# A change to a kernel

A Trainium2 kernel in raw Bass. Each change is traced through the code before it is run; then its result is given, and at the end why.

## The inputs

From the reference program:

~~~python
kernel_name = 'mk_decoder_preln_d4_seqx_r4_55d34e'
~~~

The reference program's inputs, by name, type and shape:

~~~text
x: float32 [8, 100, 256]
ctx_1024: float32 [8, 361, 256]
ctxb_2048x8: float32 [8, 361, 8]
mask_Bx1x1xS2_if1: int32 [8, 1, 1, 361]
mask_BxSxS2_bk0: bool [8, 100, 361]
L0_attn_w_q: float32 [16, 64, 256]
L0_attn_w_k: float32 [16, 64, 256]
L0_attn_w_v: float32 [16, 64, 256]
L0_attn_w_o: float32 [1024, 256]
L0_xattn_Wq: float32 [256, 256]
L0_xattn_bq: float32 [256]
L0_xattn_Wk: float32 [256, 256]
L0_xattn_bk: float32 [256]
L0_xattn_Wv: float32 [256, 256]
L0_xattn_bv: float32 [256]
L0_xattn_Wo: float32 [256, 256]
L0_xattn_bo: float32 [256]
L0_ffn_Ws1: float32 [256, 128]
L0_ffn_Ws2: float32 [128, 256]
L0_ffn_W1: float32 [8, 256, 128]
L0_ffn_W2: float32 [8, 128, 256]
L0_ffn_Wr: float32 [256, 8]
L1_attn_Wq: float32 [256, 256]
L1_attn_bq: float32 [256]
L1_attn_Wk: float32 [256, 256]
L1_attn_bk: float32 [256]
L1_attn_Wv: float32 [256, 256]
L1_attn_bv: float32 [256]
L1_attn_Wo: float32 [256, 256]
L1_attn_bo: float32 [256]
L1_xattn_Wq: float32 [256, 256]
L1_xattn_bq: float32 [256]
L1_xattn_Wk: float32 [256, 256]
L1_xattn_bk: float32 [256]
L1_xattn_Wv: float32 [256, 256]
L1_xattn_bv: float32 [256]
L1_xattn_Wo: float32 [256, 256]
L1_xattn_bo: float32 [256]
L1_ffn_gate_w: float32 [256, 8]
L1_ffn_gate_b: float32 [8]
L1_ffn_w1: float32 [8, 256, 1024]
L1_ffn_b1: float32 [8, 1024]
L1_ffn_w2: float32 [8, 1024, 256]
L1_ffn_b2: float32 [8, 256]
L1_ffn_ws1: float32 [256, 1024]
L1_ffn_bs1: float32 [1024]
L1_ffn_ws2: float32 [1024, 256]
L1_ffn_bs2: float32 [256]
L2_attn_delta: float32 [256, 2, 1]
L2_attn_alpha: float32 [256, 2, 1]
L2_attn_beta: float32 [256, 2, 1]
L2_attn_gamma: float32 [256, 2]
L2_attn_omega: float32 [256]
L2_xattn_Wq: float32 [256, 256]
L2_xattn_Wkv: float32 [512, 256]
L2_xattn_Wout: float32 [256, 256]
L2_ffn_Wr: float32 [8, 256]
L2_ffn_W1: float32 [8, 256, 1024]
L2_ffn_W2: float32 [8, 1024, 256]
L3_attn_q_c: float32 [64, 256]
L3_attn_beta: float32 [16]
L3_attn_Wq: float32 [256, 256]
L3_attn_bq: float32 [256]
L3_attn_Wk: float32 [256, 256]
L3_attn_bk: float32 [256]
L3_attn_Wv: float32 [256, 256]
L3_attn_bv: float32 [256]
L3_attn_Wo: float32 [256, 256]
L3_attn_bo: float32 [256]
L3_xattn_Wq: float32 [256, 256]
L3_xattn_Wk: float32 [256, 256]
L3_xattn_Wv: float32 [256, 256]
L3_xattn_Wo: float32 [256, 256]
L3_xattn_bo: float32 [256]
L3_ffn_Wg: float32 [256, 256]
L3_ffn_bg: float32 [256]
L3_ffn_We: float32 [8, 256, 256]
L3_ffn_be: float32 [8, 256]
~~~

## The kernel

This version passes the check below. Parts that the changes do not touch are left out, as marked.

~~~python
from contextlib import ExitStack
import numpy as np
import concourse.bass as bass
from concourse import mybir
B, S, E = 8, 100, 256
P = 128
KC = E // P
SKV = 361
CH = 121
NCH = 3
PADKV = CH * NCH
LAST = SKV - CH * (NCH - 1)
# ... lines 13 to 23 left out
class Net:
    def __init__(self, nc, ctx, dram):
        self.nc, self.ctx, self.dram = nc, ctx, dram
        self.x = ctx.enter_context(nc.sbuf_tensor("x", [S, B, E], F32))
        self.ident = ctx.enter_context(nc.sbuf_tensor("ident", [P, P], F32))
# ... lines 29 to 32 left out
        self.wide = ctx.enter_context(nc.psum_tensor("wide", [P, 4, 512], F32))
# ... lines 34 to 37 left out
    def sem(self, name):
        self.sems.append(self.nc.alloc_semaphore(name=name))
# ... lines 40 to 49 left out
def load_weights(sp, net, pairs, loaded):
    for tile, source in pairs:
        sp.dma_start(tile, source).then_inc(loaded, 16)
    return 16 * len(pairs)
# ... lines 54 to 79 left out
class Context:
# ... lines 81 to 84 left out
    def load(self, sp, net, which=(0, 1, 2)):
# ... lines 86 to 88 left out
    def wait(self, engine, b):
        for (b0, _), loaded in zip(self.parts, self.loaded):
            if b0 == b:
                engine.wait_ge(loaded, 16)
# ... lines 93 to 96 left out
class Ahead:
# ... lines 98 to 100 left out
        self.net = net
# ... lines 102 to 107 left out
    def bank(self, u):
# ... lines 109 to 111 left out
    def project(self, pe, what, u):
        kind, b, i = what
        bank, ctxt = self.bank(u), self.net.context.tile
        if kind == "k":
            for k in range(KC):
                last = pe.matmul(bank[:, 0:SKV], self.wk[:, k, i * P:(i + 1) * P], ctxt[:, b, k, :], start=k == 0, stop=k == KC - 1)
            return last
        for c in range(*self.V_PARTS[i]):
            at = (c - self.V_PARTS[i][0]) * E
            rows = self.rows_of(c)
            for k in range(KC):
                last = pe.matmul(bank[0:rows, at:at + E], ctxt[:, b, k, c * CH:c * CH + rows], self.wv[:, k, :], start=k == 0, stop=k == KC - 1)
        return last
    def copy(self, act, what, u):
        kind, b, i = what
        bank = self.bank(u)
# ... lines 128 to 132 left out
class Given:
    def __init__(self, net, ctx, name):
        self.kd = ctx.enter_context(net.nc.sbuf_tensor(name + "_kd", [P, B, KC, PADKV], F32))
        self.v1 = ctx.enter_context(net.nc.sbuf_tensor(name + "_v1", [CH, B, NCH, 16 * 17 + 32 - 17], F32))
# ... lines 137 to 145 left out
def l0_attn(net):
    nc, dram = net.nc, net.dram
    H, D = 16, 64
    HD = H * D
    MC = HD // P
    PAIRS = B // 2
    OCTETS = 2 * B
    PS = 2 * S
    J = MC // 2
    HALF = HD // 2
    order = [("xt", 0, 0)]
    order += [(w, 0, i) for w in "qk" for i in (0, 1)]
    early, late = {}, {}
    for o in range(OCTETS):
        pair, at = divmod(o, 4)
# ... lines 161 to 178 left out
    unit = {what: u for u, what in enumerate(order)}
    RING = 3
    with ExitStack() as ctx:
        def sb(name, shape, dt=F32):
            return ctx.enter_context(nc.sbuf_tensor("l0a_" + name, shape, dt))
# ... lines 184 to 188 left out
        qt, kt = sb("qt", [P, 2, MC, PS]), sb("kt", [P, 2, MC, PS])
# ... lines 190 to 194 left out
        pt = sb("pt", [S, 2, 2, J, S])
        yt = sb("yt", [P, 2, MC, S])
        sem = {n: net.sem("l0a_" + n) for n in (
            "x0_loaded", "x1_loaded", "ident_loaded", "qk0_loaded", "qk1_loaded", "causal_loaded", "wv_loaded", "wo_loaded",
            "var_ready", "std_ready", "xn_ready", "unit_psum", "unit0_free", "unit1_free", "unit2_free",
            "s_psum", "s_taken", "s_ready", "e_ready", "p_ready", "pt_psum", "pt_ready", "y_psum", "y_ready")}
        unit_free = [sem[f"unit{i}_free"] for i in range(RING)]
# ... lines 202 to 204 left out
            engine.wait_ge(sem["unit_psum"], unit[what] + 1)
        def wait_read(engine, what):
            engine.wait_ge(unit_free[unit[what] % RING], unit[what] // RING + 1)
        with nc.Block() as block:
# ... lines 209 to 211 left out
                sp.dma_start(net.ident[:], dram["ident"]).then_inc(sem["ident_loaded"], 16)
# ... lines 213 to 222 left out
            def _(pe):
                def project(what):
# ... lines 225 to 232 left out
                        pe.wait_ge(sem["xn_ready"], n + 1)
# ... lines 234 to 260 left out
                    last.then_inc(sem["unit_psum"], 1)
                def score(o):
# ... lines 263 to 269 left out
                    cols = slice(b % 2 * S, (b % 2 + 1) * S)
# ... lines 271 to 371 left out
                pool.wait_ge(sem["xn_ready"], 1)
                pool.memset(net.tiles.kt[:], -1.0)
            @block.vector
            def _(dve):
                def shift(o):
# ... lines 377 to 395 left out
                    last.then_inc(sem["xn_ready"], 1)
# ... lines 397 to 432 left out
def cross_attn16(net, name, rope=False, biases=False, key_mask=False, gate=False, fresh=False):
    nc, dram = net.nc, net.dram
    H, D, V, Q = 16, 16, 32, 4
    W = D + 1
    NQ = H // Q
    QUADS = B * NQ
    SCALE = D ** -0.5
    R = 32
    MASKED = -2.0 ** 100
    TURN = (2, 3, 0, 1)
# ... lines 443 to 449 stand in the diff
    with ExitStack() as ctx:
        def sb(n, shape, dt=F32):
            return ctx.enter_context(nc.sbuf_tensor(name + "_" + n, shape, dt))
        wk, wv, wq, wo = (None if fresh and n in ("wk", "wv") else sb(n, [P, KC, E]) for n in ("wk", "wv", "wq", "wo"))
        kd = net.given.kd if fresh else sb("kd", [P, B, KC, PADKV])
        both = sb("both", [P, 2 * B * KC * S])
        xt = both[:, 0:B * KC * S].rearrange("p (k b s) -> p k b s", k=KC, b=B)
        qt = both[:, B * KC * S:2 * B * KC * S].rearrange("p (b k s) -> p b k s", k=KC, b=B)
        sums = both[:].rearrange("p (b g s) -> p b g s", b=B, g=NQ)
        if biases:
            bq, bk = sb("bq", [P, KC]), sb("bk", [P, KC])
            bv = sb("bv", [P, KC] if rope else [P, E])
        if gate:
# ... lines 463 to 469 stand in the diff
            maskrow = sb("maskrow", [B, KC, PADKV])
            dram_mask = nc.dram_tensor(name + "_mask", (B, KC, PADKV), F32).ap()
# ... lines 472 to 480 stand in the diff
        mx = sb("mx", [S, 2, P])
# ... lines 482 to 484 left out
        delta = sb("delta", [S, 2, E])
# ... lines 486 to 492 stand in the diff
            "back_psum", "y_ready", "yt_psum", "yt_ready", "out_psum", "out_done")}
        unit_free = [sem[f"unit{i}_free"] for i in range(4)]
# ... lines 495 to 500 left out
        wide = net.wide
        scored = (net.turned[:, 0, :], net.turned[:, 1, :], net.summed[:, 0, :], net.summed[:, 1, :])
# ... lines 503 to 519 stand in the diff
        UNITS = len(order)
        def freed(bank):
# ... lines 522 to 529 stand in the diff
            return v_bank[c // 2][0:rows_of(c), b % 2, (c % 2) * E:(c % 2 + 1) * E].rearrange("s (h d) -> s h d", h=H)
        with nc.Block() as block:
            @block.sync
            def _(sp):
# ... lines 534 to 540 stand in the diff
                    load_weights(sp, net, [(wv[:], dram[name + "_wv"])] + ([(bv[:], dram[name + "_bv"] if rope else dram[name + "_bv"].partition_broadcast(P))] if biases else []),
                                 sem["wv_loaded"])
                if key_mask:
                    load_weights(sp, net, [(maskrow[:].bitcast(I32), dram["key_mask"]), (valid[:].bitcast(I32), dram["key_words"].rearrange("p b c -> p (b c)"))], sem["words_loaded"])
                load_weights(sp, net, [(wq[:], dram[name + "_wq"])] + ([(bq[:], dram[name + "_bq"])] if biases else []), sem["wq_loaded"])
                if not fresh:
                    load_weights(sp, net, [(q4[W::R], dram["mask_on" if key_mask else "mask_off"])], sem["row_loaded"])
                load_weights(sp, net, [(wo[:], dram[name + "_wo"])] + ([(bo[:], dram[name + "_bo"].partition_broadcast(S))] if bo is not None else []), sem["wo_loaded"])
                if key_mask:
# ... lines 550 to 552 left out
                    for jj in range(2):
                        sp.dma_start(kt[W::R, jj], dram_mask.partition_broadcast(Q)).then_inc(sem["mask_spread"], 16)
                def spread_queries(half):
                    if fresh and half == 0:
                        sp.wait_ge(sem["q4_clear"], 1)
                    sp.wait_ge(sem["q_ready"], KC * (half + 1))
                    for j in range(0, P // D, 1 if fresh else 2):
                        to = R * (j % Q) + 1
                        sp.dma_start(q4[to:to + D, j // Q, half * HALF:(half + 1) * HALF], qt[j * D:(j + 1) * D, half * HALF:(half + 1) * HALF]).then_inc(q_spread[half], 16)
                def spread_keys(group):
                    b0, b1 = GROUPS[group]
                    if fresh:
                        sp.wait_ge(sem["kt_clear"], b1 // 2)
                    else:
                        sp.wait_ge(sem["kt_clear"], 1)
                        sp.wait_ge(sem["k_ready"], KC * b1)
                    for j in range(0, P // D, 1 if fresh else 2):
                        to = R * (j % Q) + 1
                        sp.dma_start(kt[to:to + D, j // Q, b0:b1], kd[j * D:(j + 1) * D, b0:b1]).then_inc(kt_spread[group], 16)
# ... lines 572 to 577 left out
            def _(pe):
                keep_busy(pe, net, 18 if fresh else 12)
                def project(what):
                    u = unit[what]
                    kind, b, m = what
                    bank = wide[:, u % 4, :]
                    if u >= 4:
                        pe.wait_ge(unit_free[u % 4], u // 4)
                    if kind == "k":
                        for k in range(KC):
                            last = pe.matmul(bank[:, 0:SKV], wk[:, k, m * P:(m + 1) * P], ctxt[:, b, k, :], start=k == 0, stop=k == KC - 1)
                    elif kind == "some":
                        pe.wait_ge(sem["valid_ready"], 1)
                        last = pe.matmul(bank[:, 0:B * NCH], ones[:], valid[:], start=True, stop=True)
                    elif kind == "x":
                        pe.wait_ge(sem["xn_ready"], 2 * b + 2)
# ... lines 594 to 610 stand in the diff
                        pe.wait_ge(v_free, b - 1)
                    for c in range(NCH):
                        bank = v_bank[c // 2][0:rows_of(c), b % 2, (c % 2) * E:(c % 2 + 1) * E]
                        for k in range(KC):
                            last = pe.matmul(bank, ctxt[:, b, k, c * CH:c * CH + rows_of(c)], wv[:, k, :], start=k == 0, stop=k == KC - 1)
# ... lines 616 to 673 left out
                def project_y(b):
# ... lines 675 to 680 left out
                        last = pe.matmul(net.turned[0:S, b % 2, 0:E], yt[:, b % 2, k, :], wo[:, k, :], start=k == 0, stop=k == KC - 1)
# ... lines 682 to 700 stand in the diff
                                project(("some", 0, 0))
                            for a in range(HALF):
# ... lines 703 to 711 stand in the diff
                            for m in range(KC):
                                project(("q", t - 2, m))
                if fresh:
                    for a in range(HALF):
                        project(("x", a, 0))
# ... lines 717 to 722 left out
                for bank in range(4):
                    pe.wait_ge(unit_free[bank], freed(bank))
# ... lines 725 to 757 left out
            def _(act):
                norm_stats_scalar(act, net, sem["var_ready"], sem["std_ready"])
                act.preload_act_table(ACT.Exp)
# ... lines 761 to 769 stand in the diff
                    act.drain().then_inc(sem["k_ready"], 1)
                def turned_x(a):
                    u = unit["x", a, 0]
                    act.wait_ge(sem["unit_psum"], u + 1)
                    act.activation(xt[:, :, 2 * a:2 * a + 2, :], wide[:, u % 4, 0:2 * KC * S].rearrange("p (k c s) -> p k c s", k=KC, c=2),
                                   ACT.Copy).then_inc(unit_free[u % 4], 1)
                    act.drain().then_inc(sem["xt_ready"], 1)
                def values(b):
                    act.wait_ge(sem["v_psum"], b + 1)
                    for c in range(NCH):
                        last = act.activation(values_of(b, c), values_psum(b, c), ACT.Copy)
                    last.then_inc(sem["v_ready"], 1)
                def gated(b):
                    act.wait_ge(sem["v_taken"], b + 1)
# ... lines 784 to 795 stand in the diff
                    if t == 1:
                        if rope:
# ... lines 798 to 810 left out
                def exps(n, turns):
                    for j in turns:
# ... lines 813 to 816 left out
                        act.activation(pt[:, h % 8], scored[j][0:CH, 0:NCH * S].rearrange("s (c t) -> s c t", c=NCH), ACT.Exp).then_inc(sem["p_ready"], 1)
# ... lines 818 to 827 left out
                def take(n):
                    act.wait_ge(sem["w_psum"], n + 1)
# ... lines 830 to 835 stand in the diff
                    if n < QUADS:
# ... lines 837 to 844 left out
            def _(pool):
# ... lines 846 to 860 left out
                if fresh:
                    pool.wait_ge(sem["xn_ready"], B)
                    pool.memset(q4[:], 0.0)
                    pool.drain().then_inc(sem["q4_clear"], 1)
# ... lines 865 to 870 stand in the diff
                        to = R * (j % Q) + 1
                        pool.dma_start(q4[to:to + D, j // Q, half * HALF:(half + 1) * HALF], qt[j * D:(j + 1) * D, half * HALF:(half + 1) * HALF]).then_inc(q_pool[half], 16)
                def spread_keys(group):
                    b0, b1 = GROUPS[group]
                    pool.wait_ge(sem["k_ready"], KC * b1)
# ... lines 876 to 882 stand in the diff
                    spread_queries(1)
# ... lines 884 to 899 stand in the diff
                for b in range(B):
                    dve.bn_aggr(net.moments[:, b, :], net.stats[:, b, :])
                dve.drain()
# ... lines 903 to 911 stand in the diff
                for b in range(B):
                    normalise(dve, net, xn[:, b, :], b).then_inc(sem["xn_ready"], 1)
# ... lines 914 to 929 left out
                def values(b):
                    dve.wait_ge(sem["v_psum"], b + 1)
                    for c in range(NCH):
# ... lines 933 to 937 left out
                def queries(half, m):
# ... lines 939 to 972 stand in the diff
                    if not rope and not fresh and 2 <= t < B - 1:
                        values(t)
                    if key_mask and t == 1:
                        u = unit["some", 0, 0]
# ... lines 977 to 994 stand in the diff
                                      wide[0:S, 2 * pair:2 * pair + 2, 0:SKV], X_AX, ALU.max).then_inc(sem["m_ready"], 1)
                def with_maxima(n):
                    b, g = n // NQ, n % NQ
                    dve.wait_ge(sem["mt_psum"], n + 1)
                    if n + 1 < QUADS:
                        dve.wait_ge(sem["s_psum"], Q * (n + 2))
# ... lines 1001 to 1004 left out
                def got(b):
# ... lines 1006 to 1009 left out
                def divide(b):
                    if b >= 2:
                        dve.wait_ge(sem["yt_psum"], b - 1)
                    dve.tensor_tensor(y[:, b % 2], got(b)[:, :, 0:D], rs[:, b % 2].unsqueeze(2).broadcast_to([S, H, D]), ALU.mult).then_inc(sem["y_ready"], 1)
# ... lines 1014 to 1044 left out
def l2_cross(net):
    nc, dram = net.nc, net.dram
    D = 64
    SCALE = D ** -0.5
    HALF = B // 2
    COLS = HALF * S
    STEPS = KC * B
    kt, v = net.ahead.kt, net.ahead.v
    order = [("x", a, 0) for a in range(HALF)] + [("q", half, m) for half in range(2) for m in range(KC)]
    unit = {what: u for u, what in enumerate(order)}
    RING = 4
    def rows_of(c):
        return CH if c < NCH - 1 else LAST
    with ExitStack() as ctx:
        def sb(n, shape, dt=F32):
            return ctx.enter_context(nc.sbuf_tensor("l2x_" + n, shape, dt))
# ... lines 1061 to 1064 left out
        xt, qt = sb("xt", [P, KC, B, S]), sb("qt", [P, KC, B, S])
# ... lines 1066 to 1069 left out
        pt = sb("pt", [CH, 2, 2, NCH, S])
        yt = sb("yt", [P, 2, KC, S])
        sem = {n: net.sem("l2x_" + n) for n in (
            "wq_loaded", "wo_loaded", "words_loaded", "var_ready", "std_ready", "cleared", "xn_ready",
            "unit_psum", "unit0_free", "unit1_free", "unit2_free", "unit3_free", "s_psum", "m_ready", "e_ready", "p_ready", "t_psum", "pt_ready",
            "y_psum", "yt_ready", "out_psum", "out_done")}
        unit_free = [sem[f"unit{i}_free"] for i in range(RING)]
# ... lines 1077 to 1086 left out
        with nc.Block() as block:
# ... lines 1088 to 1093 left out
            def _(pe):
                keep_busy(pe, net, 12)
                def project(what):
                    kind, b, i = what
                    u = unit[what]
                    out = ring[u % RING]
                    if u >= RING:
                        pe.wait_ge(unit_free[u % RING], u // RING)
                    if kind == "x":
                        pe.wait_ge(sem["xn_ready"], 2 * b + 2)
                        for c in range(2):
                            for k in range(KC):
                                last = pe.transpose(out[:, (2 * k + c) * S:(2 * k + c + 1) * S], xn[:, 2 * b + c, k * P:(k + 1) * P], net.ident[0:S, 0:S])
                    else:
                        wait_read(pe, ("x", 2 * b + 1, 0))
                        for k in range(KC):
                            last = pe.matmul(out[:, 0:COLS], wq[:, k, i * P:(i + 1) * P],
                                             xt[:, k, b * HALF:(b + 1) * HALF, :].rearrange("p b s -> p (b s)"), start=k == 0, stop=k == KC - 1)
                    last.then_inc(sem["unit_psum"], 1)
# ... lines 1113 to 1171 left out
                    act.wait_ge(sem["unit_psum"], u + 1)
# ... lines 1173 to 1176 left out
                    act.wait_ge(sem["unit_psum"], u + 1)
# ... lines 1178 to 1216 left out
                    normalise(dve, net, xn[:, b, :], b).then_inc(sem["xn_ready"], 1)
                def copy_q(half, m):
                    u = unit["q", half, m]
                    dve.wait_ge(sem["unit_psum"], u + 1)
# ... lines 1221 to 1255 left out
def top_two_vector(dve, net, t, gap_ready, exp_ready, both=None, both_ready=None):
# ... lines 1257 to 1281 left out
        self.which = sb("which", [S, B, 8], U32)
# ... lines 1283 to 1290 left out
def l0_ffn(net):
    nc, dram = net.nc, net.dram
# ... lines 1293 to 1295 left out
    HALF = B * S // 2
    with ExitStack() as ctx:
        def sb(n, shape, dt=F32):
            return ctx.enter_context(nc.sbuf_tensor("l0f_" + n, shape, dt))
# ... lines 1300 to 1313 left out
        sem = {n: net.sem("l0f_" + n) for n in (
            "loaded", "w0", "w1", "w2", "var_ready", "std_ready", "xn_ready", "xt_psum", "xt_ready", "l_psum",
            "gap_ready", "exp_ready", "h_psum", "h_ready", "y_psum", "y_added")}
        wide, turned, summed = net.wide, net.turned, net.summed
# ... lines 1318 to 1336 left out
                    pe.wait_ge(sem["xn_ready"], b + 1)
                    if b >= 2:
                        pe.wait_ge(sem["xt_ready"], b - 1)
# ... lines 1340 to 1344 left out
                    pe.wait_ge(sem["xt_ready"], b + 1)
# ... lines 1346 to 1375 left out
                                   ACT.Copy).then_inc(sem["xt_ready"], 1)
# ... lines 1377 to 1394 left out
                    normalise(dve, net, xn[:, b % 2, :], b).then_inc(sem["xn_ready"], 1)
# ... lines 1396 to 1422 left out
def l1_attn(net):
    nc, dram = net.nc, net.dram
    H, D, V, Q, R = 16, 16, 32, 4, 32
    NQ = H // Q
    HALF = B // 2
    with ExitStack() as ctx:
        def sb(n, shape, dt=F32):
            return ctx.enter_context(nc.sbuf_tensor("l1a_" + n, shape, dt))
# ... lines 1431 to 1441 left out
        unit = sb("unit", [S, 2 * E])
# ... lines 1443 to 1446 left out
        shift = sb("shift", [S, 1])
# ... lines 1448 to 1454 left out
        sem = {n: net.sem("l1a_" + n) for n in (
            "loaded", "var_ready", "std_ready", "xn_ready", "xt_psum", "xt_ready", "qkv_psum", "qkv_ready", "sq_ready", "sum_ready",
            "root_ready", "qk_ready", "qkt_psum", "qkt_ready", "qm_ready", "cos_psum", "den_ready", "wt_ready", "w_psum", "sums_ready",
            "back_psum", "y_ready", "yt_psum", "yt_ready", "out_psum", "out_done")}
        wide, turned, summed = net.wide, net.turned, net.summed
        def bank_and_place(h):
            return (h % 8) // 2, 2 * (h // 8) + h % 2
        with nc.Block() as block:
# ... lines 1463 to 1466 left out
            def _(pe):
                keep_busy(pe, net, 18)
                def turn_x(b, slot, first):
                    pe.wait_ge(sem["xn_ready"], b + 1)
                    if not first:
                        pe.wait_ge(sem["xt_ready"], b - 1)
# ... lines 1473 to 1478 left out
                    pe.wait_ge(sem["xt_ready"], b + 1)
# ... lines 1480 to 1529 left out
                def project(b):
                    pe.wait_ge(sem["yt_ready"], b + 1)
                    for k in range(KC):
                        last = pe.matmul(summed[0:S, 1, E:2 * E], yt[:, b % 2, k, :], wo[:, k, :], start=k == 0, stop=k == KC - 1)
                    last.then_inc(sem["out_psum"], 1)
# ... lines 1535 to 1555 left out
            def _(act):
# ... lines 1557 to 1560 left out
                                   turned[:, slot, 0:KC * S].rearrange("p (k s) -> p k s", k=KC), ACT.Copy).then_inc(sem["xt_ready"], 1)
# ... lines 1562 to 1570 left out
                def scores(b, pair):
                    banks = slice(2 * pair, 2 * pair + 2)
                    got = wide[0:S, banks, 0:NQ * S]
# ... lines 1574 to 1624 left out
                    normalise(dve, net, xn[:, slot, :], b).then_inc(sem["xn_ready"], 1)
# ... lines 1626 to 1702 left out
    nc, dram = net.nc, net.dram
# ... lines 1704 to 1720 left out
        def sb(n, shape, dt=F32):
            return ctx.enter_context(nc.sbuf_tensor("l1f_" + n, shape, dt))
# ... lines 1723 to 1725 left out
        before, ones = sb("before", [S, S]), sb("ones", [S, P])
# ... lines 1727 to 1732 left out
        zeros = sb("zeros", [P, E])
# ... lines 1734 to 1755 left out
        sem = {n: net.sem("l1f_" + n) for n in (
            "loaded", "shared_loaded", "w0", "w1", "w2", "r0", "r1", "r2", "zeros_ready", "cleared", "var_ready", "std_ready", "xn_ready",
            "xt_psum", "xt_ready", "l_psum", "gap_ready", "exp_ready", "both_ready", "count_psum", "tiles_ready", "place_ready",
            "scattered", "sh_psum", "sh_ready", "sy_psum", "sy_added", "rt_psum", "rt_ready", "h_psum", "h_ready",
            "y_psum", "y_ready", "stored0", "stored1", "wk_loaded", "wv_loaded", "unit_psum", "unit0_free", "unit1_free", "unit2_free", "unit3_free")}
        unit_free = [sem[f"unit{i}_free"] for i in range(4)]
        gathered = [net.sem(f"l1f_gathered{i}") for i in range(TOP * B)]
        wide, turned, summed = net.wide, net.turned, net.summed
# ... lines 1764 to 1817 left out
                    pe.wait_ge(sem["xt_ready"], b + 1)
# ... lines 1819 to 1822 left out
                    pe.wait_ge(sem["xn_ready"], b + 1)
                    if b >= 2:
                        pe.wait_ge(sem["xt_ready"], b - 1)
# ... lines 1826 to 1883 left out
                def project(u):
                    if u >= 4:
                        pe.wait_ge(unit_free[u % 4], u // 4)
                    ahead.project(pe, units[u], u).then_inc(sem["unit_psum"], 1)
# ... lines 1888 to 2044 left out
        def sb(n, shape, dt=F32):
            return ctx.enter_context(nc.sbuf_tensor("l2a_" + n, shape, dt))
# ... lines 2047 to 2071 left out
                def project(u):
                    if u >= 4:
                        pe.wait_ge(unit_free[u % 4], u // 4)
                    ahead.project(pe, units[u], u).then_inc(sem["unit_psum"], 1)
# ... lines 2076 to 2171 left out
        def sb(n, shape, dt=F32):
            return ctx.enter_context(nc.sbuf_tensor("l2f_" + n, shape, dt))
# ... lines 2174 to 2253 left out
                def project(what):
                    kind, b, i = what
                    u = unit[what]
                    bank = wide[:, u % RING, :]
                    if u >= RING:
                        pe.wait_ge(unit_free[u % RING], u // RING)
                    if kind == "k":
                        if i == 0:
                            net.context.wait(pe, b)
                        for k in range(KC):
                            last = pe.matmul(bank[:, 0:SKV], wk[:, k, i * P:(i + 1) * P], net.context.tile[:, b, k, :], start=k == 0, stop=k == KC - 1)
                    else:
                        for c in range(*V_PARTS[i]):
                            at = (c - V_PARTS[i][0]) * E
                            for k in range(KC):
                                last = pe.matmul(bank[0:rows_of(c), at:at + E], net.context.tile[:, b, k, c * CH:c * CH + rows_of(c)], wv[:, k, :],
                                                 start=k == 0, stop=k == KC - 1)
                    last.then_inc(sem["unit_psum"], 1)
# ... lines 2272 to 2436 left out
def l3_attn(net):
# ... lines 2438 to 2457 left out
    with ExitStack() as ctx:
        def sb(n, shape, dt=F32):
            return ctx.enter_context(nc.sbuf_tensor("l3a_" + n, shape, dt))
# ... lines 2461 to 2465 left out
        bq, qs, sel = sb("bq", [P, 2, KC]), sb("qs", [P, 2, KC]), sb("sel", [P, 2])
# ... lines 2467 to 2474 left out
        kt, qt = sb("kt", [P, KC, TOKENS]), sb("qt", [P, KC, 2, TOKENS])
# ... lines 2476 to 2496 left out
        def copy_x(engine, what):
            u = unit[what]
            out = xt[:].rearrange("p k (s t) -> p k t s", t=T)[:, :, 2 * what[1]:2 * what[1] + 2, :]
            got = ring[u % RING][:, 0:2 * KC * S].rearrange("p (k c s) -> p k c s", k=KC, c=2)
# ... lines 2501 to 2505 left out
        with nc.Block() as block:
# ... lines 2507 to 2517 left out
            def _(pe):
                keep_busy(pe, net, 18)
                def project(what):
                    kind, n, i = what
                    u = unit[what]
                    out = ring[u % RING]
                    if u >= RING:
                        pe.wait_ge(unit_free[u % RING], u // RING)
                    if kind == "x":
                        pe.wait_ge(sem["xn_ready"], 2 * n + 2)
                        for k in range(KC):
                            for c in range(2):
                                last = pe.transpose(out[:, (2 * k + c) * S:(2 * k + c + 1) * S], xn[:, 2 * n + c, k * P:(k + 1) * P], net.ident[0:S, 0:S])
                    elif kind in "kq":
                        w = wk if kind == "k" else wq
                        t0, t1 = HALVES[n]
                        for k in range(KC):
                            last = pe.matmul(out[:, 0:t1 - t0], w[:, k, i * P:(i + 1) * P], xt[:, k, t0:t1], start=k == 0, stop=k == KC - 1)
                    elif kind == "a":
                        wait_read(pe, ("k", n, i // G))
                        rows = slice(R * (i % G), R * (i % G + 1))
                        t0, t1 = HALVES[n]
                        last = pe.matmul(out[:, 0:t1 - t0], qc[rows, i // G, :], kt[rows, i // G, t0:t1], start=True, stop=True)
                    elif kind == "v":
                        for k in range(KC):
                            last = pe.matmul(out[0:rows_of(n), 0:E], xt[:, k, tokens_of(n)], wv[:, k, :], start=k == 0, stop=k == KC - 1)
                    elif kind == "c":
                        for j in range(4 * i, 4 * i + 4):
                            pe.wait_ge(sem["cw_ready"], shifts["a", int(n >= 3), j] + 1)
                            last = pe.transpose(out[0:rows_of(n), j % 4 * P:(j % 4 + 1) * P], cwt[:, j, tokens_of(n)], net.ident[:])
                    last.then_inc(sem["unit_psum"], 1)
# ... lines 2549 to 2773 left out
            def _(dve):
# ... lines 2775 to 2784 left out
                def shift(n, j):
# ... lines 2786 to 2853 left out
def l3_ffn(net):
    nc, dram = net.nc, net.dram
    BANKS = NE * E // 512
    with ExitStack() as ctx:
        def sb(n, shape, dt=F32):
            return ctx.enter_context(nc.sbuf_tensor("l3f_" + n, shape, dt))
# ... lines 2860 to 2982 left out
def more_layouts(a, d, wide, col):
# ... lines 2984 to 3011 left out
    H, D, C = 16, 16, 64
# ... lines 3013 to 3024 left out
    at = np.arange(P)
# ... lines 3026 to 3059 left out
def _layouts(a):
# ... lines 3061 to 3088 left out
    words[:, 0:SKV] = a["mask_Bx1x1xS2_if1"].reshape(B, SKV)
    d["key_mask"] = np.stack([words] * KC, axis=1)
    d["key_words"] = words.reshape(B, NCH, CH).transpose(2, 0, 1)
    bits = np.zeros((B, S, -(-SKV // 4) * 4), np.bool_)
    bits[:, :, 0:SKV] = a["mask_BxSxS2_bk0"]
    d["query_mask"] = bits.view(np.int32)
    D = 16
# ... lines 3096 to 3107 stand in the diff
    return {k: np.ascontiguousarray(v) for k, v in d.items()}
# ... lines 3109 to 3118 left out
~~~

## The check

Each version is built for the chip and then run in the instruction-level simulator with its race detector on. The run must end, and the outputs must be finite and agree with the reference within bounds. A version can fail by a data race, a semaphore race, a deadlock, NaN or inf, wrong values, a read of memory that it has not written, or a refusal by the build. The simulator fills memory that was never written with NaN and refuses most reads of bytes that still belong to an earlier tile.

## Change 1, to the kernel above

~~~diff
--- before.py
+++ after.py
@@ -443,7 +443,6 @@
     LOW = 400
     HALF = B // 2
     COLS = HALF * S
-    CELLS = 6
     GROUPS = ((0, 2), (2, 4), (4, B))
     ctxt = None if fresh else net.context.tile
     kt, q4 = net.tiles.kt, net.tiles.q4
@@ -463,7 +462,6 @@
             energy = sb("energy", [CH, B * NCH, 8])
             gates = sb("gates", [CH, B * NCH])
         if rope:
-            swap = sb("swap", [P, P])
             cos, sin = sb("cos", [P, SKV]), sb("sin", [P, SKV])
         bo = sb("bo", [S, E]) if name + "_bo" in dram else None
         if key_mask:
@@ -472,9 +470,9 @@
             valid = sb("valid", [CH, B * NCH])
             ones, some = sb("ones", [CH, P]), sb("some", [P, B])
         xn = sb("xn", [S, B, E])
-        pt = sb("pt", [P, 2 * CELLS * COLS] if rope else [P, 2 * Q * NCH * S])
+        pt = sb("pt", [P, 3 * 2 * KC * COLS] if rope else [P, 2 * Q * NCH * S])
         if rope:
-            with_cos, with_sin = (pt[:, i * CELLS * COLS:(i + 1) * CELLS * COLS].rearrange("p (u s) -> p u s", u=CELLS) for i in range(2))
+            with_cos, with_sin, moved = (pt[:, i * 2 * KC * COLS:(i + 1) * 2 * KC * COLS].rearrange("p (u m s) -> p u m s", u=2, m=KC) for i in range(3))
         pt = pt[0:CH, 0:2 * Q * NCH * S].rearrange("p (h c s) -> p h c s", h=2 * Q, c=NCH)
         q2 = sb("q2", [P, 2, S])
         v1 = net.given.v1 if fresh else sb("v1", [CH, B, NCH, H * W + V - W])
@@ -486,7 +484,7 @@
         sem = {n: net.sem(name + "_" + n) for n in (
             "wk_loaded", "wv_loaded", "wq_loaded", "wo_loaded", "rope_loaded", "energy_loaded", "words_loaded", "row_loaded",
             "var_ready", "std_ready", "gate_sum", "gate_exp", "gate_ready", "ones_ready", "q4_clear", "kt_clear", "mask_ready", "mask_stored", "valid_ready",
-            "unit_psum", "unit0_free", "unit1_free", "unit2_free", "unit3_free", "xn_ready", "xt_ready", "rope_ready",
+            "unit_psum", "unit0_free", "unit1_free", "unit2_free", "unit3_free", "xn_ready", "xt_ready", "some_ready", "moved", "rotated",
             "v_psum", "v_taken", "v_ready", "k_ready", "q_ready", "kt0_spread", "kt1_spread", "kt2_spread", "q0_spread", "q1_spread",
             "kt0_pool", "kt1_pool", "kt2_pool", "q0_pool", "q1_pool", "mask_spread",
             "s_psum", "m_ready", "mt_psum", "q2_ready", "t_even", "t_odd", "p_ready", "w_psum", "sums_ready",
@@ -503,17 +501,13 @@
         v_bank = (net.turned, net.summed)
         SPREAD = 16 * (P // D) // (1 if fresh else 2)
         order = []
-        for t in range(B + 1):
-            if t < B and not fresh:
+        for t in range(B):
+            if not fresh:
                 order += [("k", t, m) for m in range(KC)]
-            if rope and t >= 1:
-                order += [("kr", t - 1, m) for m in range(KC)]
             if key_mask and t == 1:
                 order.append(("some", 0, 0))
             if t == 1:
                 order += [("x", a, 0) for a in range(HALF)]
-            if rope and t in (3, 4):
-                order += [("qr", t - 3, m) for m in range(KC)]
             if t in (2, 3):
                 order += [("q", t - 2, m) for m in range(KC)]
         unit = {what: u for u, what in enumerate(order)}
@@ -522,8 +516,13 @@
             return sum(u % 4 == bank for u in range(UNITS))
         def rows_of(c):
             return CH if c < NCH - 1 else LAST
-        def cell(kind, b, m):
-            return (KC * b + m) % 4 if kind in ("k", "kr") else 4 + m
+        turns_of = []
+        for t in range(B):
+            turns_of.append(("k", t))
+            if t in (2, 3):
+                turns_of.append(("q", t - 2))
+        place_of = {what: n for n, what in enumerate(turns_of)}
+        HALF_TURN = [i + D // 2 if i % D < D // 2 else i - D // 2 for i in range(32)]
         def values_of(b, c):
             return v1[0:rows_of(c), b, c, 0:H * W].rearrange("s (h w) -> s h w", w=W)[:, :, 0:D]
         def values_psum(b, c):
@@ -534,7 +533,7 @@
                 if not fresh:
                     load_weights(sp, net, [(wk[:], dram[name + "_wk"])] + ([(bk[:], dram[name + "_bk"])] if biases else []), sem["wk_loaded"])
                 if rope:
-                    load_weights(sp, net, [(cos[:], dram["rope_cos"]), (sin[:], dram["rope_sin"]), (swap[:], dram["rope_swap"])], sem["rope_loaded"])
+                    load_weights(sp, net, [(cos[:], dram["rope_cos"]), (sin[:], dram["rope_sin"])], sem["rope_loaded"])
                 if gate:
                     load_weights(sp, net, [(energy[:], dram["energy"])], sem["energy_loaded"])
                 if not fresh:
@@ -594,17 +593,11 @@
                         for c in range(2):
                             for k in range(KC):
                                 last = pe.transpose(bank[:, (2 * k + c) * S:(2 * k + c + 1) * S], xn[:, 2 * b + c, k * P:(k + 1) * P], net.ident[0:S, 0:S])
-                    elif kind == "q":
+                    else:
                         pe.wait_ge(sem["xt_ready"], 2 * b + 2)
                         for k in range(KC):
                             last = pe.matmul(bank[:, 0:COLS], wq[:, k, m * P:(m + 1) * P],
                                              xt[:, k, b * HALF:(b + 1) * HALF, :].rearrange("p b s -> p (b s)"), start=k == 0, stop=k == KC - 1)
-                    else:
-                        raw = unit["k" if kind == "kr" else "q", b, m]
-                        cols = SKV if kind == "kr" else COLS
-                        pe.wait_ge(unit_free[raw % 4], raw // 4 + 1)
-                        pe.matmul(bank[:, 0:cols], net.ident[:], with_cos[:, cell(*what), 0:cols], start=True, stop=False)
-                        last = pe.matmul(bank[:, 0:cols], swap[:], with_sin[:, cell(*what), 0:cols], start=False, stop=True)
                     last.then_inc(sem["unit_psum"], 1)
                 def values(b):
                     if b >= 2:
@@ -682,19 +675,13 @@
                     last.then_inc(sem["out_psum"], 1)
                 def project_context():
                     pe.wait_ge(sem["wk_loaded"], 32 if biases else 16)
-                    for t in range(B + 1 if rope else B):
-                        if t < B:
-                            net.context.wait(pe, t)
-                            for m in range(KC):
-                                project(("k", t, m))
+                    for t in range(B):
+                        net.context.wait(pe, t)
+                        for m in range(KC):
+                            project(("k", t, m))
                         if t == 1:
                             pe.wait_ge(sem["wv_loaded"], 32 if biases else 16)
                             values(0)
-                        if rope and t >= 1:
-                            if t == 1:
-                                pe.wait_ge(sem["rope_loaded"], 48)
-                            for m in range(KC):
-                                project(("kr", t - 1, m))
                         if t == 1:
                             values(1)
                             if key_mask:
@@ -703,9 +690,6 @@
                                 project(("x", a, 0))
                         if 2 <= t < B - 1:
                             values(t)
-                        if rope and t in (3, 4):
-                            for m in range(KC):
-                                project(("qr", t - 3, m))
                         if t in (2, 3):
                             if t == 2:
                                 pe.wait_ge(sem["wq_loaded"], 32 if biases else 16)
@@ -761,9 +745,9 @@
                 if biases:
                     act.wait_ge(sem["wk_loaded"], 32)
                 def keys(b, m):
-                    u = unit["kr" if rope else "k", b, m]
+                    u = unit["k", b, m]
                     act.wait_ge(sem["unit_psum"], u + 1)
-                    if biases and not rope:
+                    if biases:
                         act.activation(kd[:, b, m, 0:SKV], wide[:, u % 4, 0:SKV], ACT.Identity, bias=bk[:, m:m + 1]).then_inc(unit_free[u % 4], 1)
                     else:
                         act.activation(kd[:, b, m, 0:SKV], wide[:, u % 4, 0:SKV], ACT.Copy).then_inc(unit_free[u % 4], 1)
@@ -784,12 +768,9 @@
                     for c in range(NCH):
                         last = act.activation(values_of(b, c), values_of(b, c), ACT.Copy, scale=gates[0:rows_of(c), b * NCH + c:b * NCH + c + 1])
                     last.then_inc(sem["v_ready"], 1)
-                for t in range(B + 1 if rope else B):
+                for t in range(B):
                     if rope and t == 1:
                         values(0)
-                    if rope and t >= 1:
-                        for m in range(KC):
-                            keys(t - 1, m)
                     if not rope and not fresh:
                         for m in range(KC):
                             keys(t, m)
@@ -830,6 +811,7 @@
                     act.activation(sums[:, n // NQ, n % NQ, :], scored[0][:, LOW:LOW + S], ACT.Copy).then_inc(sem["sums_ready"], 1)
                 if rope:
                     values(B - 1)
+                    act.wait_ge(sem["rotated"], len(turns_of))
                 if gate:
                     gated(B - 1)
                 for n in range(QUADS + 2):
@@ -865,6 +847,22 @@
                     for pair in range(1, B // 2):
                         pool.memset(kt[:, :, 2 * pair:2 * pair + 2], -1.0)
                         pool.drain().then_inc(sem["kt_clear"], 1)
+                def rotated(kind, b):
+                    n = place_of[kind, b]
+                    pool.wait_ge(sem["moved"], n + 1)
+                    if kind == "k":
+                        pool.tensor_tensor(kd[:, b, :, 0:SKV], with_cos[:, n % 2, :, 0:SKV], moved[:, n % 2, :, 0:SKV], ALU.add).then_inc(sem["rotated"], 1)
+                        pool.drain().then_inc(sem["k_ready"], KC)
+                        return
+                    pool.tensor_tensor(with_cos[:, n % 2], with_cos[:, n % 2], moved[:, n % 2], ALU.add)
+                    if b == 0:
+                        pool.wait_ge(sem["some_ready"], 1)
+                    pool.drain()
+                    for m in range(KC):
+                        last = pool.tensor_tensor(qt[:, b * HALF:(b + 1) * HALF, m, :], with_cos[:, n % 2, m].rearrange("p (b s) -> p b s", b=HALF),
+                                                  some[:, b * HALF:(b + 1) * HALF].unsqueeze(2).broadcast_to([P, HALF, S]), ALU.mult)
+                    last.then_inc(sem["rotated"], 1)
+                    pool.drain().then_inc(sem["q_ready"], KC)
                 def spread_queries(half):
                     pool.wait_ge(sem["q_ready"], KC * (half + 1))
                     for j in range(1, P // D, 2):
@@ -876,7 +874,17 @@
                     for j in range(1, P // D, 2):
                         to = R * (j % Q) + 1
                         pool.dma_start(kt[to:to + D, j // Q, b0:b1], kd[j * D:(j + 1) * D, b0:b1]).then_inc(kt_pool[group], 16)
-                if not fresh:
+                if rope:
+                    for what in turns_of:
+                        rotated(*what)
+                        if what == ("k", 1):
+                            spread_keys(0)
+                        if what == ("k", 3):
+                            spread_keys(1)
+                        if what[0] == "q":
+                            spread_queries(what[1])
+                    spread_keys(2)
+                elif not fresh:
                     spread_keys(0)
                     spread_queries(0)
                     spread_keys(1)
@@ -884,16 +892,25 @@
                     spread_keys(2)
             @block.vector
             def _(dve):
-                def rotate(b, m):
-                    u = unit["k", b, m]
-                    at = cell("k", b, m)
-                    if b >= 2:
-                        dve.wait_ge(sem["unit_psum"], unit["kr", b - 2, m] + 1)
-                    dve.wait_ge(sem["unit_psum"], u + 1)
-                    dve.scalar_tensor_tensor(out=with_cos[:, at, 0:SKV], in0=wide[:, u % 4, 0:SKV], scalar=bk[:, m:m + 1], in1=cos[:],
-                                             op0=ALU.add, op1=ALU.mult)
-                    dve.scalar_tensor_tensor(out=with_sin[:, at, 0:SKV], in0=wide[:, u % 4, 0:SKV], scalar=bk[:, m:m + 1], in1=sin[:],
-                                             op0=ALU.add, op1=ALU.mult).then_inc(unit_free[u % 4], 1)
+                def rotate(kind, b):
+                    n = place_of[kind, b]
+                    if n >= 2:
+                        dve.wait_ge(sem["rotated"], n - 1)
+                    for m in range(KC):
+                        u = unit[kind, b, m]
+                        dve.wait_ge(sem["unit_psum"], u + 1)
+                        if kind == "k":
+                            got, shift, at = wide[:, u % 4, 0:SKV], bk[:, m:m + 1], slice(0, SKV)
+                            by_cos, by_sin = cos[:], sin[:]
+                            to_cos, to_sin = with_cos[:, n % 2, m, 0:SKV], with_sin[:, n % 2, m, 0:SKV]
+                        else:
+                            got, shift, at = wide[:, u % 4, 0:COLS].rearrange("p (b s) -> p b s", b=HALF), bq[:, m:m + 1], slice(0, COLS)
+                            by_cos, by_sin = (t[:, 0:S].unsqueeze(1).broadcast_to([P, HALF, S]) for t in (cos, sin))
+                            to_cos, to_sin = (t[:, n % 2, m].rearrange("p (b s) -> p b s", b=HALF) for t in (with_cos, with_sin))
+                        dve.scalar_tensor_tensor(out=to_sin, in0=got, scalar=shift, in1=by_sin, op0=ALU.add, op1=ALU.mult)
+                        dve.scalar_tensor_tensor(out=to_cos, in0=got, scalar=shift, in1=by_cos, op0=ALU.add, op1=ALU.mult).then_inc(unit_free[u % 4], 1)
+                    dve.drain()
+                    dve.stream_shuffle(moved[:, n % 2, :, at], with_sin[:, n % 2, :, at], HALF_TURN).then_inc(sem["moved"], 1)
                 for b in range(B):
                     dve.bn_stats(net.stats[:, b, :], net.x[:, b, :])
                 dve.drain()
@@ -903,9 +920,8 @@
                 dve.tensor_scalar(net.std[:], net.moments[:, :, 1:2], EPS, None, ALU.add).then_inc(sem["var_ready"], 1)
                 if rope:
                     dve.wait_ge(sem["wk_loaded"], 32)
-                    dve.wait_ge(sem["rope_loaded"], 48)
-                    for m in range(KC):
-                        rotate(0, m)
+                    dve.wait_ge(sem["rope_loaded"], 32)
+                    rotate("k", 0)
                 dve.wait_ge(sem["std_ready"], 1)
                 dve.reciprocal(net.rstd[:], net.std[:])
                 dve.drain()
@@ -939,34 +955,15 @@
                     u = unit["q", half, m]
                     got = wide[:, u % 4, 0:COLS].rearrange("p (b s) -> p b s", b=HALF)
                     dve.wait_ge(sem["unit_psum"], u + 1)
-                    if rope:
-                        at = cell("q", half, m)
-                        if half == 1:
-                            dve.wait_ge(sem["unit_psum"], unit["qr", 0, m] + 1)
-                        table = cos[:, 0:S].unsqueeze(1).broadcast_to([P, HALF, S])
-                        dve.scalar_tensor_tensor(out=with_cos[:, at, :].rearrange("p (b s) -> p b s", b=HALF), in0=got, scalar=bq[:, m:m + 1], in1=table,
-                                                 op0=ALU.add, op1=ALU.mult)
-                        table = sin[:, 0:S].unsqueeze(1).broadcast_to([P, HALF, S])
-                        dve.scalar_tensor_tensor(out=with_sin[:, at, :].rearrange("p (b s) -> p b s", b=HALF), in0=got, scalar=bq[:, m:m + 1], in1=table,
-                                                 op0=ALU.add, op1=ALU.mult).then_inc(unit_free[u % 4], 1)
-                        return
                     dst = qt[:, half * HALF:(half + 1) * HALF, m, :]
                     if biases:
                         dve.tensor_scalar(dst, got, bq[:, m:m + 1], SCALE, ALU.add, ALU.mult).then_inc(unit_free[u % 4], 1)
                     else:
                         dve.tensor_scalar(dst, got, SCALE, None, ALU.mult).then_inc(unit_free[u % 4], 1)
                     dve.drain().then_inc(sem["q_ready"], 1)
-                def rotated_queries(half, m):
-                    u = unit["qr", half, m]
-                    dve.wait_ge(sem["unit_psum"], u + 1)
-                    dve.scalar_tensor_tensor(out=qt[:, half * HALF:(half + 1) * HALF, m, :], in0=wide[:, u % 4, 0:COLS].rearrange("p (b s) -> p b s", b=HALF), scalar=SCALE,
-                                             in1=some[:, half * HALF:(half + 1) * HALF].unsqueeze(2).broadcast_to([P, HALF, S]),
-                                             op0=ALU.mult, op1=ALU.mult).then_inc(unit_free[u % 4], 1)
-                    dve.drain().then_inc(sem["q_ready"], 1)
                 for t in range(B):
                     if rope and t >= 1:
-                        for m in range(KC):
-                            rotate(t, m)
+                        rotate("k", t)
                     if not rope and not fresh and t == 1:
                         values(0)
                         values(1)
@@ -977,18 +974,18 @@
                         dve.wait_ge(sem["unit_psum"], u + 1)
                         dve.tensor_reduce(some[:], wide[:, u % 4, 0:B * NCH].rearrange("p (b c) -> p b c", c=NCH), X_AX, ALU.max).then_inc(unit_free[u % 4], 1)
                         dve.drain()
-                        dve.tensor_scalar(some[:], some[:], 0.0, None, ALU.is_gt)
+                        dve.tensor_scalar(some[:], some[:], 0.0, SCALE, ALU.is_gt, ALU.mult).then_inc(sem["some_ready"], 1)
                     if gate and t == 1:
                         dve.wait_ge(sem["gate_exp"], 1)
                         dve.tensor_scalar(gates[:], gates[:], 1.0, None, ALU.add)
                         dve.drain()
                         dve.reciprocal(gates[:], gates[:]).then_inc(sem["gate_ready"], 1)
-                    if rope and t in (3, 4):
-                        for m in range(KC):
-                            rotated_queries(t - 3, m)
                     if t in (2, 3):
-                        for m in range(KC):
-                            queries(t - 2, m)
+                        if rope:
+                            rotate("q", t - 2)
+                        else:
+                            for m in range(KC):
+                                queries(t - 2, m)
                 def highest(n, pair):
                     dve.wait_ge(sem["s_psum"], Q * n + 2 * pair + 2)
                     dve.tensor_reduce(mx[:, n % 2, :].rearrange("s (i r) -> s i r", r=R)[:, 2 * pair:2 * pair + 2, 0:1],
@@ -3096,12 +3093,8 @@
     r = np.arange(P) % D
     inv = (1.0 / np.float32(10000.0) ** (np.arange(0, D, 2, dtype=np.float32) / np.float32(D))).astype(np.float32)
     angle = (np.arange(SKV, dtype=np.float32)[None, :] * inv[r % (D // 2)][:, None]).astype(np.float32)
-    d["rope_cos"], d["rope_sin"] = np.cos(angle), np.sin(angle)
-    swap = np.zeros((P, P), np.float32)
-    for p in range(P):
-        lower = r[p] < D // 2
-        swap[p + D // 2 if lower else p - D // 2, p] = -1.0 if lower else 1.0
-    d["rope_swap"] = swap
+    to_lower = np.where(r < D // 2, np.float32(1), np.float32(-1))
+    d["rope_cos"], d["rope_sin"] = np.cos(angle), np.sin(angle) * to_lower[:, None]
     rows = np.minimum(np.arange(PADKV), SKV - 1)
     d["energy"] = a["ctxb_2048x8"][:, rows].reshape(B * NCH, CH, 8).transpose(1, 0, 2)
     more_layouts(a, d, wide, col)
~~~

### Trace

1. Hunks, in order.
- CELLS goes.
- The `swap` SBUF tensor goes.
- `pt` for rope is cut into `with_cos`, `with_sin`, `moved`, each [P, 2, KC, 400].
- Semaphores: `rope_ready` goes; `some_ready`, `moved`, `rotated` come.
- `order` loses the "kr" and "qr" units.
- `cell` goes; `turns_of`, `place_of`, `HALF_TURN` come.
- The rope load has two tables instead of three.
- PE loses the rotation matmuls and the `rope_loaded` wait.
- ACT loses `keys` for rope and gains a wait on `rotated`.
- Pool gains `rotated` and, for rope, a loop over `turns_of` with the spreads between the turns.
- DVE gains `rotate(kind, b)` with a shuffle, and the `some` scaling.
- The host `rope_sin` table is signed, and `rope_swap` goes.

2. Space. COLS = 4*100 = 400. Before, `pt` was 2*6*400 = 4800 floats; now it is 3*2*2*400 = 4800. `swap` frees 128 floats, so there is no growth. The generator reads `pt` while it is being unpacked, before `pt` is rebound to its [CH, ...] view. That closes the late-binding question.

3. Semaphore total: are the 256 on the core, of which some are reserved, exceeded with two more? The printed phases name far more than 256 between them (this function alone names about 60, plus l0a, l2x, l1f and others). Each phase's set must therefore be recycled. The recycling lines are left out; a rise of two is small.

4. Signs. The old matrix gave out[p] = -(x*sin)[p+8] for the lower half and +(x*sin)[p-8] for the upper. The new table has sin positive for r < 8 and negative for the rest. `HALF_TURN` gives i+8 for i%16 < 8, else i-8. Output partition 0 takes `with_sin` of partition 8, which is negative; output 8 takes partition 0, positive. Both agree with the old result. The map is its own inverse, so a reading of the mask as source or as destination gives the same result. It stays within 32 partitions and repeats every 16, so each quadrant gets the right permutation. The Trainium skill's Vector page lists STREAM_SHUFFLE at 1× on fp32, so the dtype is usable.

5. Units. k0 = u0,1; k1 = u2,3; some = u4; x0..x3 = u5..8; k2 = u9,10; q0 = u11,12; k3 = u13,14; q1 = u15,16; k4..k7 = u17..24. PE issues k(t), then some and x at t=1, then q at t=2,3, which is the same order. u4 needs unit_free[0] >= 1, given by DVE `rotate("k", 0)`. u12 needs unit_free[0] >= 3, given by u0, u4, u8 (u8 is an x unit, freed by ACT). u15 needs unit_free[3] >= 3: u3, u7, u11. Every unit has one freeing instruction: the `to_cos` op for k and q, the reduce for some, `turned_x` for x. `freed(bank)` counts over the shortened order, so the final PE waits are met.

6. DVE to Pool, places k0=0, k1=1, k2=2, q0=3, k3=4, q1=5, k4..k7=6..9. In `rotate`, each m waits on unit_psum, writes `to_sin`, then `to_cos`. `dve.drain()` follows, then the shuffle reads `with_sin`. The read after write is closed by the drain, and `moved` rises only after the shuffle, with `with_cos` already landed. The DVE order is k0, k1, k2, q0, k3, q1, k4 and on, because q runs at the end of t=2 and t=3. That matches Pool's loop over `turns_of`.

7. Slot reuse. At n=2 DVE waits rotated >= 1, which is place 0 finished; at n=9 it waits >= 8, place 7 finished. Pool gives `rotated` on the k add, or on the last multiply for q. Slot n%2 of `with_cos` and `moved` is then no longer read, and `with_sin` of n-2 was read by the shuffle before `moved`, before that Pool op. Closed.

8. Pool q branch. The add is in place in `with_cos[:, n % 2]`; `pool.drain()` stands before the multiplies that read it. Partitions are the same for every operand, so each core reads what it wrote itself. `some` is written by the DVE `tensor_scalar`, whose completion raises `some_ready`, and Pool waits on it at b=0. At b=1 the wait is already behind it. All operands are SBUF: kd, `with_cos`, `moved`, qt, `some`. The no-PSUM rule for GpSimd is kept. DVE has one PSUM tensor input per op, with cos or sin in SBUF.

9. Columns. For k only 0:361 of each row is written, shuffled and added, through `at = slice(0, SKV)`. For q all 400 are. No unwritten column is read. kd's columns 361 and 362 were not written by the old `keys` either; their writer is left out. A padding write on ACT ordered only through the old `k_ready` would lose its order, but no printed line shows one.

10. Counts. `k_ready` rises by KC = 2 per k turn from `pool.drain().then_inc(sem["k_ready"], KC)`: 4 after k1, 8 after k3, 16 after k7. The waits KC*b1 are 4, 8, 16. `q_ready` gives 2 and 4 for KC*(half+1). Pool calls `spread_keys(0)` after k1, `spread_keys(1)` after k3, each `spread_queries` after its own q, and `spread_keys(2)` at the end, so it never waits for its own later work. Is an increment of 2 on a drain legal? The Trainium skill's overview says compute semaphores go by 1, in contrast with 16 for DMA, so the step of 2 leaves some build risk. No printed line settles it; each threshold is a multiple of 2, so the arithmetic is sound.

11. Could there be a cycle? Pool k0 needs moved 1, from DVE after PE's k0. DVE k2 needs Pool k0. Pool q0 needs `some_ready`, raised by DVE at t=1. PE's some unit needs `valid_ready`, whose producer is left out. DVE reaches `rotate("q", 0)` after t=1 and waits on u12, which needs `xt_ready` from ACT. ACT no longer waits on any k unit, and reaches `turned_x` after value copies fed by PE. No edge leads back.

12. ACT `exps` write floats 0..2399 of `pt`, over `with_cos` and half of `with_sin`. `act.wait_ge(sem["rotated"], len(turns_of))` asks for 10, and ten turns each give one. After that no DVE or Pool access to the three areas is outstanding. ACT's loop ends at t=7 instead of 8; the dropped trip held `keys(7)`, and `values(B - 1)` stands outside the loop.

13. `sums` overlays xt and qt. Pool's qt writes precede `q_ready`, then the spread DMAs; their waits in `score` are left out and were needed before too. Pool's own q DMAs wait on `q_ready` after the drain.

14. Values. `some` is now 0 or SCALE, and qt = rotated*some, equal to rotated*SCALE*flag as before. The printed non-rope code does not read `some`. `rope_loaded` is now waited at 32 for two loads by DVE, the one remaining printed reader, and `rope_swap` has no reader left. Signed `rope_sin` is loaded only here in the printed lines.

15. Weighing. No printed line leads to a failure. The riskiest new access is the overwrite of the rotation scratch by `exps`, closed by the wait for `rotated` at 10. Next is DVE's slot reuse, closed by the wait at n-1. The remaining risks are the increment by KC on a drain and ordering that hidden lines took from ACT's old `k_ready`. The forecast is a pass.

Verdict before the run: it passes the check (chance of passing: 84 in 100).

### Result

The version passed the check. It also gave the right result on a Trainium2 chip.

## Why change 1 passed

A near version failed with a data race:

~~~text
RaceCondition: Single-core race (core 0)
WRITE(l0x_pt) without proper synchronization with prior op READ(l0x_pt) which is Pool instruction #41, but this WRITE is only synchronized with Pool instructions through #40.
Prior Instruction I-3522 :  PL TensorTensor wait:S[l0x_moved]>=9 out=[dt.float32@l0x_kd_set+4356:[[5808, 128], [363, 2], [1, 361]]] in=[dt.float32@l0x_pt_set:[[4800, 128], [400, 2], [1, 361]], dt.float32@l0x_pt_set+3200:[[4800, 128], [400, 2], [1, 361]]] op=AluOpType.add  update:S[l0x_rotated]++1
[cut]
~~~

From that version to this one:

~~~diff
--- before.py
+++ after.py
@@ -812,4 +812,5 @@
                 if rope:
                     values(B - 1)
+                    act.wait_ge(sem["rotated"], len(turns_of))
                 if gate:
                     gated(B - 1)
~~~

The riskiest place is the shared scratch. `with_cos`, `with_sin` and `moved` are cuts of the same `l0x_pt` tensor whose first 2*4*3*100 = 2400 floats per partition later hold the softmax output of `exps`. Before the change, ACT ran `keys(7, m)` before any `exps`. That waited for the "kr" matmuls, the last readers of the scratch. The change moves the last read to Pool's `rotated` and takes `keys` off ACT for rope. The waits in `score` are left out; the early scores likely need only the first spreads of keys and queries. The message shows that the near version's writer was not held until Pool's last turns.

`act.wait_ge(sem["rotated"], len(turns_of))` restores the order. There are ten turns and each adds one, so the wait asks for 10.

The near version lacks exactly this line. Its message names a Pool add that waits for `l0x_moved` >= 9, so n = 8. The output offset 4356 = 6*726 makes it turn ("k", 6). It reads `pt` at 0 (`with_cos`, slot 0) and at 3200 (`moved`, slot 0). The writer was ordered with Pool only through #40, one short of that #41. The message leaves the writer unnamed; it is likely ACT's `activation(pt[:, h % 8], ...)`. The rule comes from the message and the code: a write to reused bytes must be ordered after every earlier read on another engine.

The trace in hindsight. The forecast was right. Step 12 decided it: it found the overlap of floats 0..2399 and closed it with the wait for 10; the near run confirms that this line is needed. Step 3 goes further than the printed lines in "name far more than 256 between them". The six printed lists hold 60+24+22+16+26+42 = 190 names, plus TOP*B with TOP not printed, so the printed lines do not show that excess. Other counts hold. The pass settles, for the build and simulator, the increment by KC on a drain (step 10), the semaphore total (step 3) and the padding order that step 9 left open on hidden lines; the chip's right result is separate evidence. Steps 3, 9, 11 and 13 leaned on left-out lines.

To carry over. When a change moves the last reader of a scratch buffer to another engine and the buffer is reused under another name, check that the later writer waits for that reader's full count, since its old wait may have gone with the removed block.
